# A change to a kernel

A Trainium2 kernel in raw Bass. Each change is traced through the code before it is run; then its result is given, and at the end why.

## The inputs

The reference program's inputs, by name, type and shape:

~~~text
x: float32 [16, 100, 512]
ctx_1024: float32 [16, 361, 256]
L0_xattn_Wq: float32 [512, 2048]
L0_xattn_Wk: float32 [256, 2048]
L0_xattn_Wv: float32 [256, 2048]
L0_xattn_Wo: float32 [2048, 512]
L0_xattn_gq: float32 [128]
L0_xattn_gk: float32 [128]
L0_ffn_w_gate: float32 [2048, 512]
L0_ffn_w_up: float32 [2048, 512]
L0_ffn_w_down: float32 [512, 2048]
~~~

## The kernel

This version passes the check below. Parts that the changes do not touch are left out, as marked.

~~~python
import concourse.bass as bass
from concourse import mybir
from contextlib import ExitStack
F32 = mybir.dt.float32
F32R = mybir.dt.float32r
BF16 = mybir.dt.bfloat16
FP8 = mybir.dt.float8e4
ALU = mybir.AluOpType
ACT = mybir.ActivationFunctionType
AX = mybir.AxisListType
P = 128
B, SQ, DIM = 16, 100, 512
SK, CD = 361, 256
H, D = 16, 128
INNER = H * D
FF = 2048
T = B * SQ
EPS = 1e-5
SKR = 19
SKP = SK + 1
DC, CC, FC = DIM // P, CD // P, FF // P
HG = 4
NG = H // HG
KW = [121, 120, 120]
KO = [0, 121, 241]
QS = 4
GB = 4
GT = GB * SQ
# ... lines 29 to 35 left out
QW32 = P // HG
TILES = -(-T // TT)
LAST_TOK = T - TT
def build(nc, x, ctxT, ctx_k, wq, wk, wv, wo, gq, gk, w_ff, ident_in, had_in, out):
# ... lines 40 to 43 left out
    with ExitStack() as top:
        def sbt(ctx, name, shape, dt=F32):
            return ctx.enter_context(nc.sbuf_tensor(name, shape, dt))
        def sem(name):
            return top.enter_context(nc.semaphore(name))
# ... lines 49 to 53 left out
        ident = sbt(top, "ident", [P, P])
        rq_all = sbt(top, "rq_all", [SQ, B, H])
        neg_half = sbt(top, "neg_half", [P, 1])
        asums = sbt(top, "asums", [P, 3])
# ... lines 58 to 62 left out
        with ExitStack() as ctx:
# ... lines 64 to 74 left out
            queries(nc, sbt, sem, passed, weights, ident, rq_all, neg_half, asums, d_q, x, wq, wk, wv, gq, gk, w_ff,
                    ctxT, ctx_k, ident_in, q_dram)
            attention(nc, sbt, sem, passed, weights, ident, rq_all, neg_half, asums, w127, d_q, d_o, d_first, ctxT, ctx_k, w_ff,
                      q_dram, rk_dram, o_dram, o_in, wt_dram, wo, d_wo, wo_first)
        feed_forward(nc, sbt, sem, passed, ident, neg_half, w127, o_in, d_o, d_first, x, wo, d_wo, wo_first, had_in, o_dram,
                     wt_dram, out)
def due(count):
    return not isinstance(count, int) or count > 0
# ... lines 83 to 86 left out
def query_factors(nc, rq_all, neg_half, g, part):
    rows = rq_all[:, bass.ds(g * GB, GB), 2 * part:2 * part + 2]
    return nc.gpsimd.tensor_tensor(rows, rows, neg_half[0:SQ, :].unsqueeze(2).to_broadcast([SQ, GB, 2]), op=ALU.pow)
def queries(nc, sbt, sem, passed, weights, ident, rq_all, neg_half, asums, d_q, x, wq, wk, wv, gq, gk, w_ff, ctxT,
            ctx_k, ident_in, q_dram):
    wk_hi, wk_lo, wv_sb, sel = (weights[k] for k in ("wk_hi", "wk_lo", "wv", "sel"))
# ... lines 93 to 95 left out
    with ExitStack() as ctx:
        sb = lambda name, shape, dt=F32: sbt(ctx, name, shape, dt)
# ... lines 98 to 110 left out
        sq = sb("sq1", [P, 2, HG, GT])
        ms = sb("ms1", [P, GT])
# ... lines 113 to 126 left out
        p_ss, v_ms, p_rq, v_rq = s("p1_ss"), s("v1_ms"), s("p1_rq"), s("v1_rq")
# ... lines 128 to 144 left out
        def _(sp):
# ... lines 146 to 148 left out
            sp.dma_start(ident[:], ident_in).then_inc(d_id, 16)
# ... lines 150 to 162 left out
            def group(g, last):
                for h in range(H):
# ... lines 165 to 172 left out
                    sp.dma_start(dst, q_out[:, h % QS, :].rearrange("p (b q) -> p b q", q=SQ)).then_inc(d_q[h % QS], 16)
                    if isinstance(g, int) and g == 0:
                        if h in (1, 3):
                            load_piece(4 + h // 2)
                        if h == 9:
                            sp.dma_start(wv_sb[:], wv.rearrange("(c p) n -> p c n", p=P)).then_inc(d_wv, 16)
# ... lines 179 to 184 left out
            for i in range(3):
                sp.dma_start(weights["cK_in"][0:KW[i], i, :], ctx_k[0, KO[i]:KO[i] + KW[i], :]).then_inc(d_cK, 16)
# ... lines 187 to 191 left out
        def _(pool):
            nc.gpsimd.memset(neg_half[:], -0.5).then_inc(g_const, 1)
            nc.gpsimd.memset(sel[:], 0.0).then_inc(g_const, 1)
            pool.wait_ge(g_const, 2)
            nc.gpsimd.memset(sel[:, QW32 - 1:QW32], 1.0).then_inc(g_const, 1)
# ... lines 197 to 218 left out
        def _(pe):
            pe.wait_ge(d_id, 16)
            pe.wait_ge(g_const, 3)
            def transposes(g):
                if due(g * DC):
                    pe.wait_ge(v_xlo, g * DC)
                for b in range(GB):
                    pe.wait_ge(v_xn, g * GB + b + 1)
                    for c in range(DC):
                        last = nc.tensor.transpose(psX[c][:, b * SQ:(b + 1) * SQ], xn[:, b, c * P:(c + 1) * P], ident[0:SQ, 0:SQ])
                    last.then_inc(p_xT, 1)
            def squares(g, k):
                pe.wait_ge(a_q, g * H + k * HG + HG)
                if k == 0:
                    if due(g):
                        pe.wait_ge(v_ms, g)
                for j in range(HG):
                    rows = slice(j * QW32, (j + 1) * QW32)
# ... lines 237 to 239 left out
            def factors(g):
                pe.wait_ge(v_ms, g + 1)
# ... lines 242 to 281 left out
            squares(G - 1, NG - 1)
            factors(G - 1)
        @block.scalar
        def _(act):
            act.wait_ge(g_const, 1)
            nc.scalar.activation(warm[:], neg_half[:], ACT.Copy)
            act.wait_ge(v_gain, 1)
            def split(i):
                act.wait_ge(d_st[i % 2], 16 * (i // 2 + 1))
                nc.scalar.activation(pieces[i][1], staged(i), ACT.Copy).then_inc(a_whi, 1)
            def split_first(k):
                act.wait_ge(d_st[0], 16)
                nc.scalar.activation(pieces[0][1][:, :, halves[k]], staged(0)[:, :, halves[k]], ACT.Copy).then_inc((a_first, a_whi)[k], 1)
            def sum_ff(g, i):
# ... lines 296 to 300 left out
                half = stage[:, c % 2, k * FF // 2:(k + 1) * FF // 2]
                total = nc.scalar.activation(half, half, ACT.Abs, accum_out=asum[:, i:i + 1])
                if k == 1:
                    total.then_inc(used[c % 2], 1)
            def high_xT(g):
                act.wait_ge(p_xT, g * GB + GB)
                for c in range(DC):
# ... lines 308 to 313 left out
                    nc.scalar.activation(xT_hi[:, c, :], psX[c][:, 0:GT], ACT.Copy).then_inc(a_xhi, 1)
            def group(g, first, last):
                for h in range(H):
# ... lines 317 to 325 left out
                    nc.scalar.activation(q_out[:, h % QS, :], psQ[h % 2][:, 0:GT], ACT.Copy, scale=gprod[:])
                    if h % HG == 0 and due(g * NG + h // HG - 1):
                        act.wait_ge(p_ss, g * NG + (h // HG - 1))
                    nc.scalar.activation(sq[:, h // HG % 2, h % HG, :], psQ[h % 2][:, 0:GT], ACT.Square).then_inc(a_q, 1)
# ... lines 330 to 337 left out
            nc.scalar.activation(cT_hi[:, 0, :, 0:SK], cT_in[:], ACT.Copy).then_inc(a_c, 1)
        @block.vector
        def _(dve):
            def split(i):
                dve.wait_ge(a_whi, i + 1)
                nc.vector.tensor_tensor(pieces[i][2], staged(i), pieces[i][1].bitcast(F32),
                                        ALU.subtract).then_inc(used[i % 2], 1)
            def split_first(k):
                dve.wait_ge((a_first, a_whi)[k], 1)
                nc.vector.tensor_tensor(pieces[0][2][:, :, halves[k]], staged(0)[:, :, halves[k]],
                                              pieces[0][1][:, :, halves[k]].bitcast(F32), ALU.subtract).then_inc((v_first, used[0])[k], 1)
            def sum_pieces(g):
                for i in range(2):
                    dve.wait_ge(used[i], g * 2 + 3)
                nc.vector.tensor_reduce(asums[:, bass.ds(g - 1, 1)], asum[:], axis=AX.X, op=ALU.add).then_inc(v_asum, 1)
            def statistics(g, batches):
# ... lines 354 to 360 left out
                if GB - 1 in batches:
                    dve.wait_ge(v_agg, (g + 1) * GB)
                    nc.vector.tensor_scalar(ve[:], mv[:, :, 1], EPS, None, ALU.add).then_inc(v_ve, 1)
            def norm(g, batches):
                dve.wait_ge(g_rstd, g + 1)
                for b in batches:
                    if due((g - 1) * GB + b + 1):
                        dve.wait_ge(p_xT, (g - 1) * GB + b + 1)
                    nc.vector.tensor_scalar(xn[:, b, :], x_in[:, b, :], mv[:, b, 0:1], rstd[:, b:b + 1],
                                            ALU.subtract, ALU.mult).then_inc(v_xn, 1)
            def factors(g):
                dve.wait_ge(p_rq, g + 1)
                nc.vector.tensor_copy(rq_all[:, bass.ds(g * GB, GB), :].rearrange("q b (k j) -> q b k j", k=NG),
                                      psR[0:SQ, :, :].rearrange("q b (j k) -> q b k j", j=HG)[:, :, 0:NG, :]).then_inc(v_rq, 1)
            def mean_squares(g):
                dve.wait_ge(p_ss, (g + 1) * NG)
                dve.wait_ge(p_rq, g)
                nc.vector.tensor_scalar(ms[:], psS[:, 0:GT], D * EPS, None, ALU.add).then_inc(v_ms, 1)
            def low_xT(g):
                for c in range(DC):
                    dve.wait_ge(a_xhi, g * DC + c + 1)
                    nc.vector.tensor_tensor(xT_lo[:, c, :], psX[c][:, 0:GT],
                                            xT_hi[:, c, :].bitcast(F32),
                                            ALU.subtract).then_inc(v_xlo, 1)
# ... lines 385 to 401 left out
            nc.vector.memset(asums[:], 0.0).then_inc(v_asum, 1)
            statistics(0, range(GB))
            dve.wait_ge(d_g, 32)
            nc.vector.tensor_tensor(gprod[:], gqk[:], gk_sb[:], ALU.mult).then_inc(v_gain, 1)
# ... lines 406 to 411 left out
                group(g, False, False)
            group(G - 1, False, True)
            dve.wait_ge(a_c, 1)
            nc.vector.tensor_tensor(cT_lo[:, 0, :, 0:SK], cT_in[:], cT_hi[:, 0, :, 0:SK].bitcast(F32), ALU.subtract)
            mean_squares(G - 1)
            sum_pieces(G - 1)
            factors(G - 1)
def attention(nc, sbt, sem, passed, weights, ident, rq_all, neg_half, asums, w127, d_stored, d_o, d_first, ctxT, ctx_k, w_ff,
# ... lines 420 to 426 stand in the diff
        sb = lambda name, shape, dt=F32: sbt(ctx, name, shape, dt)
        s = sem
        cT_in, cK_in = weights["cT_in"], weights["cK_in"]
        cT_hi, cT_lo, ones = (weights[k] for k in ("cT_hi", "cT_lo", "ones"))
        cK_hi, cK_lo = sb("cK_hi", [P, 2, 3, CD], F32R), sb("cK_lo", [P, 2, 3, CD], F32R)
        q_in = sb("q_in", [P, 2, UQ])
        q_hi, q_lo = sb("q_hi", [P, 2, UQ], F32R), sb("q_lo", [P, 2, UQ], F32R)
        rq = sb("rq", [SQ, 2, HG])
        k_hi, k_lo = sb("k_hi", [P, NG, HG, SKP], F32R), sb("k_lo", [P, NG, HG, SKP], F32R)
        sq = sb("sq2", [P, 2, HG, SKP])
        ms = sb("ms2", [P, SK])
        ms_sp, rk_sp = sb("ms_sp", [HG * SKR, SK // SKR]), sb("rk_sp", [HG * SKR, SK // SKR])
# ... lines 439 to 445 stand in the diff
        wsc = sb("wsc", [P, 3])
        bounds = sb("bounds", [P, 3 * WC, 2])
        bound = sb("bound", [P, 2])
# ... lines 449 to 459 stand in the diff
        a_q, v_q, v_rq = s("a2_q"), s("v2_q"), s("v2_rq")
        p_k, a_k, v_klo = s("p2_k"), s("a2_k"), s("v2_klo")
        p_ss, v_ms, g_rk, g_rq = s("p2_ss"), s("v2_ms"), s("g2_rk"), s("g2_rq")
        p_s, v_max, v_nb, a_ex, v_ri, a_pr = s("p2_s"), s("v2_max"), s("v2_nb"), s("a2_ex"), s("v2_ri"), s("a2_pr")
        p_t, a_pT, v_pT = s("p2_t"), s("a2_pT"), s("v2_pT")
        p_z, a_z, v_z, p_v, a_o = s("p2_z"), s("a2_z"), s("v2_z"), s("p2_v"), s("a2_o")
        p_sum, v_mean, v_bounds, v_bound = (s(n) for n in ("p2_sum", "v2_mean", "v2_bounds", "v2_bound"))
        v_below, v_wt = s("v2_below"), s("v2_wt")
        wo_slots = [w_in[:, 0, :], w_in[:, 1, :], cT_in[:].rearrange("p c k -> p (c k)")[:, 0:DIM],
                    cK_in[:].rearrange("p i c -> p (i c)")[:, 0:DIM]]
        WO_AT = {(UNITS - 2 + i // HG, i % HG): i for i in range(H // 2)}
# ... lines 471 to 473 left out
        def real(i, count):
            return not isinstance(i, int) or 0 <= i < count
        def pipeline(eng, unit):
            def batch(b, par):
                for j in range(NG):
                    unit(b * NG + j, b, j, par)
            for b in range(-1, 4):
                batch(b, b % 2)
            with eng.Fori(2, B // 2 - 1) as pair:
                batch(pair * 2, 0)
                batch(pair * 2 + 1, 1)
            batch(B - 2, 0)
            batch(B - 1, 1)
            for j in range(2):
# ... lines 488 to 493 stand in the diff
        @block.sync
        def _(sp):
            def load_q(u, b, j):
                src = q_dram[bass.ds(held(sp, b), 1), :, j * HG:(j + 1) * HG, :].rearrange("a d h q -> d (a h) q")
                if due(held(sp, u - 1)):
                    sp.wait_ge(v_q, held(sp, u - 1))
                sp.dma_start(q_in[:, j % 2, :].rearrange("p (h q) -> p h q", q=SQ), src).then_inc(d_q[j % 2], 16)
            def load_cT(b):
# ... lines 502 to 506 left out
            def load_cK(b):
                b = held(sp, b)
                src = [ctx_k[bass.ds(b, 1), KO[i]:KO[i] + KW[i], :].rearrange("a k c -> k (a c)") for i in range(3)]
                sp.wait_ge(v_cK, b)
                for i in range(3):
                    sp.dma_start(cK_in[0:KW[i], i, :], src[i]).then_inc(d_cK, 16)
            def spread_rk(u, slot):
# ... lines 514 to 517 left out
                sp.wait_ge(v_ms, done)
                sp.dma_start(ms_sp[:], ms[0:P:QW32, :].rearrange("h (i k) -> h i k", i=SKR)).then_inc(d_ms, 16)
# ... lines 520 to 524 left out
                sp.dma_start(rk[:, slot, :, :].rearrange("p h k -> p (h k)"),
                             rk_dram[slot:slot + 1, :].to_broadcast([SQ, HG * SK])).then_inc(d_rb[slot], 16)
            def store_o(u, b, j):
                tok = held(sp, b * SQ)
                dst = o_dram[j * HG:(j + 1) * HG, :, bass.ds(tok, SQ)].rearrange("h d t -> d h t")
                sp.wait_ge(a_o, held(sp, u + 1))
                apart(sp, sp_passed)
                sp.dma_start(dst, o[:, j % 2, :].rearrange("p (h q) -> p h q", q=SQ)).then_inc(d_o[j % 2], 16)
            def unit(u, b, j, par):
# ... lines 534 to 537 left out
                if isinstance(u, int) and u == -2:
                    for i in range(QS):
                        sp.wait_ge(d_stored[i], 16 * G * H // QS)
                if isinstance(u, int) and u == UNITS - 4:
                    for i in range(2):
                        sp.wait_ge(d_o[i], 16 * NG)
                    sp.dma_start(o_in[:], o_dram[:, :, 0:TT].rearrange("h d t -> d h t")).then_inc(d_first, 16)
                if real(u + 2, UNITS):
                    load_q(u + 2, b + (j + 2) // NG, (j + 2) % NG)
                    spread_rk(u + 2, j % 2)
                if real(u - 2, UNITS):
                    store_o(u - 2, b + (j - 2) // NG, (j - 2) % NG)
                if real(u - 8, CHUNKS):
                    store_w(u - 8, b - 2, j)
                if isinstance(u, int) and u == UNITS - 4:
                    sp.wait_ge(v_wt, CHUNKS)
                    sp.wait_ge(v_cT, B - 1)
                    sp.wait_ge(v_cK, B)
                    for i in range(4):
                        sp.dma_start(wo_slots[i], wo[i * D:(i + 1) * D, :]).then_inc(d_wo[i], 16)
                if isinstance(u, int) and u == UNITS - 2:
                    for i in range(4):
                        sp.wait_ge(g_wlo, i + 1)
                        sp.dma_start(wo_slots[i], wo[(i + 4) * D:(i + 5) * D, :]).then_inc(d_wo[i], 16)
            def store_w(k, piece, j):
                cols = slice(j * DIM // 2, (j + 1) * DIM // 2)
# ... lines 564 to 568 left out
            for i in range(2):
                sp.wait_ge(d_wt[i], 16 * CHUNKS // 2)
        @block.gpsimd
        def _(pool):
            def rms(u, part):
# ... lines 574 to 577 left out
                cols = slice(0, SKR // 2 + 1) if part == 0 else slice(SKR // 2 + 1, SK // SKR)
# ... lines 579 to 581 left out
            def split_wo(i):
                pool.wait_ge(p_k, HEADS)
# ... lines 584 to 586 left out
                nc.gpsimd.tensor_tensor(wo_first[1][:, i, :], wo_slots[i % 4], wo_first[0][:, i, :].bitcast(F32),
                                        op=ALU.subtract).then_inc(g_wlo, 1)
            def unit(u, b, j, par):
                for h in range(HG):
                    if h == 0 and real(u + 1, UNITS):
                        rms(u + 1, 1)
                    if h == 3 and real(u + 2, UNITS):
                        rms(u + 2, 0)
                    if h == 1 and isinstance(u, int) and 0 <= u < H // 2:
                        query_factors(nc, rq_all, neg_half, G - 1, u).then_inc(g_rq, 1)
                    if isinstance(u, int) and (u, h) in WO_AT:
# ... lines 598 to 600 left out
        def _(pe):
            def keys(m, j, h, slot):
                if due(m - 1):
                    pe.wait_ge(v_klo, m - 1)
                n = 0
                for c in range(CC):
                    col = (j * HG + h) * D
                    for w, x in ((wk_hi, cT_hi), (wk_hi, cT_lo), (wk_lo, cT_hi)):
                        last = nc.tensor.matmul(psK[h % 2][:, 0:SKP], w[:, c, col:col + D], x[:, slot, c, :],
                                                start=(n == 0), stop=(n == 3 * CC - 1))
                        n += 1
# ... lines 612 to 622 stand in the diff
                if h == 0:
                    pe.wait_ge(v_q, u + 1)
                pe.wait_ge(v_klo, n + 1)
                if due(n):
                    pe.wait_ge(v_max, n)
                cols = slice(h * SQ, (h + 1) * SQ)
                for i, (w, x) in enumerate(((q_hi, k_hi), (q_hi, k_lo), (q_lo, k_hi))):
# ... lines 630 to 647 stand in the diff
                for i in range(3):
                    for w, x in ((cK_hi, pT_hi), (cK_hi, pT_lo), (cK_lo, pT_hi)):
                        last = nc.tensor.matmul(psZ[c][:, 0:UQ], w[0:KW[i], slot, i, c * P:(c + 1) * P],
# ... lines 651 to 669 stand in the diff
                    m = n + LEAD
                    if real(n, HEADS):
                        scores(n, u, j, h)
                    if real(m, HEADS):
                        jm, hm = ahead(j, h + LEAD)
                        if jm == 0 and hm == 0:
# ... lines 676 to 692 stand in the diff
            def high_cT(b, slot):
                act.wait_ge(d_cT, b * 16)
                if due(b * H - H):
                    act.wait_ge(p_k, b * H - H)
                nc.scalar.activation(cT_hi[:, slot, :, 0:SK], cT_in[:], ACT.Copy).then_inc(a_cT, 1)
            def high_cK(b, slot):
                if due(b * 48):
                    act.wait_ge(d_cK, b * 48)
                if due((b - 1) * NG * CC):
                    act.wait_ge(p_z, (b - 1) * NG * CC)
                for i in range(3):
                    nc.scalar.activation(cK_hi[0:KW[i], slot, i, :], cK_in[0:KW[i], i, :], ACT.Copy).then_inc(a_cK, 1)
            def high_q(u, count, j):
# ... lines 706 to 708 left out
                nc.scalar.activation(q_hi[:, j % 2, :], q_in[:, j % 2, :], ACT.Copy).then_inc(a_q, 1)
            def high_k(m, j, h):
# ... lines 711 to 713 left out
                nc.scalar.activation(k_hi[:, j, h, :], psK[h % 2][:, 0:SKP], ACT.Copy)
            def square_k(m, u, j, h):
                if h == 0:
                    if due(u - 1):
                        act.wait_ge(p_ss, u - 1)
                nc.scalar.activation(sq[:, j % 2, h, :], psK[h % 2][:, 0:SKP], ACT.Square).then_inc(a_k, 1)
            def exponential(n, j, h):
                act.wait_ge(v_nb, n + 1)
                if due(n - 1):
# ... lines 723 to 741 stand in the diff
                if due(u):
                    act.wait_ge(p_v, u)
                nc.scalar.activation(z[:, 0, :], psZ[0][:, 0:UQ], ACT.Copy).then_inc(a_z, 1)
            def copy_o(u, count, j):
# ... lines 746 to 752 stand in the diff
                if due(k - 1):
                    act.wait_ge(v_wt, k - 1)
                if not isinstance(k, int):
                    apart(act, act_passed)
                act.dma_start(w_in[:, j % 2, :], src.rearrange("a p n -> p (a n)")).then_inc(d_w[j % 2], 16)
            def unit(u, b, j, par):
                if real(u - 8, CHUNKS):
                    load_w(u - 8, b - 2, j)
                for h in range(HG):
                    n = u * HG + h
# ... lines 763 to 783 stand in the diff
                        square_k(m, u + (h + LEAD) // HG, jm, hm)
            pipeline(act, unit)
        @block.vector
# ... lines 787 to 793 stand in the diff
                    nc.vector.tensor_scalar(bounds[:, w * WC:(w + 1) * WC, i], wsc[:, w:w + 1].to_broadcast([P, WC]), factor,
                                            None, ALU.mult).then_inc(v_bounds, 1)
            nc.vector.tensor_scalar(w127[:], wsc[:], 1.0 / 127.0, None, ALU.mult).then_inc(v_bounds, 1)
            def load_bound(piece):
                if isinstance(piece, int):
                    dve.wait_ge(v_bounds, 7)
                nc.vector.tensor_copy(bound[:], bounds[:, bass.ds(piece, 1), :].rearrange("p a i -> p (a i)")
                                      ).then_inc(v_bound, 1)
            def round_w(k, piece, j):
# ... lines 803 to 811 left out
                nc.vector.scalar_tensor_tensor(w_out[:, j % 2, :], w_in[:, j % 2, :], bound[:, 0:1], below[:], ALU.is_gt,
                                               ALU.subtract, saturate=False).then_inc(v_wt, 1)
            def low_cT(b, slot):
                dve.wait_ge(a_cT, b)
                nc.vector.tensor_tensor(cT_lo[:, slot, :, 0:SK], cT_in[:], cT_hi[:, slot, :, 0:SK].bitcast(F32),
                                        ALU.subtract).then_inc(v_cT, 1)
            def low_cK(b, slot):
                dve.wait_ge(a_cK, b * 3 + 3)
                for i in range(3):
                    last = nc.vector.tensor_tensor(cK_lo[0:KW[i], slot, i, :], cK_in[0:KW[i], i, :],
                                                   cK_hi[0:KW[i], slot, i, :].bitcast(F32), ALU.subtract)
                last.then_inc(v_cK, 1)
            def low_q(u, b, j):
                dve.wait_ge(a_q, u + 1)
                nc.vector.tensor_tensor(q_lo[:, j % 2, :], q_in[:, j % 2, :], q_hi[:, j % 2, :].bitcast(F32),
                                        ALU.subtract).then_inc(v_q, 1)
                nc.vector.tensor_copy(rq[:, j % 2, :], rq_all[:, bass.ds(b, 1), j * HG:(j + 1) * HG]
                                      .rearrange("p a h -> p (a h)")).then_inc(v_rq, 1)
            def low_k(m, j, h):
                dve.wait_ge(a_k, m + 1)
                nc.vector.tensor_tensor(k_lo[:, j, h, :], psK[h % 2][:, 0:SKP], k_hi[:, j, h, :].bitcast(F32),
                                        ALU.subtract).then_inc(v_klo, 1)
            def mean_squares(u):
# ... lines 835 to 847 stand in the diff
                if due(n - 1):
                    dve.wait_ge(a_pr, n - 1)
                nc.vector.reciprocal(ri[:, k], rs[:, k]).then_inc(v_ri, 1)
            def scale_scores(n, u, b, j, h):
                if h == 0:
                    dve.wait_ge(d_rb[j % 2], (b * 2 + j // 2 + 1) * 16)
                    dve.wait_ge(v_rq, u + 1)
                if due(n - 1):
                    dve.wait_ge(a_ex, n - 1)
                dve.wait_ge(p_s, n + 1)
                apart(dve, dve_passed)
                nc.vector.tensor_tensor_reduce(out=sc[:, h % 2, :], in0=psS[0:SQ, 0:SK], in1=rk[:, j % 2, h, :],
                                               scale=1.0, scalar=-3.0e38, op0=ALU.mult, op1=ALU.max,
                                               accum_out=mx[:, h % 2:h % 2 + 1]).then_inc(v_max, 1)
            def negate_max(n, j, h):
                k = slice(h % 2, h % 2 + 1)
                dve.wait_ge(v_max, n + 1)
                nc.vector.tensor_scalar(nb[:, k], mx[:, k], rq[:, j % 2, h:h + 1], -1.0, ALU.mult,
                                        ALU.mult).then_inc(v_nb, 1)
            def copy_z(u):
                dve.wait_ge(p_z, u * CC + 2)
                if due(u):
                    dve.wait_ge(p_v, u)
                nc.vector.tensor_copy(z[:, 1, :], psZ[1][:, 0:UQ]).then_inc(v_z, 1)
            def unit(u, b, j, par):
                for h in range(HG):
                    n = u * HG + h
# ... lines 875 to 892 stand in the diff
                        low_cK(b + 1, 1 - par)
                    if h == 2 and real(u + 1, UNITS):
# ... lines 895 to 901 stand in the diff
                 wt_dram, out):
    HF = FF // 2
    with ExitStack() as ctx:
        sb = lambda name, shape, dt=F32: sbt(ctx, name, shape, dt)
        s = sem
        HALF = H // 2
        wo_hi, wo_lo = (sb(n, [P, HALF, DIM], F32R) for n in ("wo_hi", "wo_lo"))
        wt = sb("wt", [P, 3, WC, FF], FP8)
        stage = sb("stage3", [P, 2, FF])
        had = sb("had", [P, HC, HB], F32R)
        o_hi, o_lo = sb("o_hi", [P, H, TT], F32R), sb("o_lo", [P, H, TT], F32R)
        x_in, xn, xr = (sb(n, [P, DIM]) for n in ("x_in3", "xn3", "xr"))
        x1 = sb("x1", [P, 3, DIM])
# ... lines 915 to 917 left out
        mx, am, rc, sq = (sb(n, [P, 2]) for n in ("mx3", "am3", "rc3", "sq3"))
        al, ald = sb("al", [P, 2]), sb("ald", [P, 1])
        mag1, mag2 = sb("mag1", [P, DIM]), sb("mag2", [P, FF])
        q1, q1T = sb("q1", [P, DIM], BF16), sb("q1T", [P, DC, TT], BF16)
        q2, q2T = sb("q2", [P, FF], BF16), sb("q2T", [P, FC, TT], BF16)
        sil = sb("sil", [P, 2, DIM])
        hid = stage[:, 0, :].rearrange("p (n j) -> p n j", j=DIM)
        half_rot = stage[:, 1, :].rearrange("p (n j) -> p n j", j=DIM)
        hT_hi, hT_lo = sb("hT_hi", [P, FC, TT], F32R), sb("hT_lo", [P, FC, TT], F32R)
        y = sb("y", [P, DIM])
        ident_b = sb("ident_b", [P, P], BF16)
        warm = sb("warm3", [P, 1])
        psB = ctx.enter_context(nc.psum_tensor("psB", [P, NB, DIM], F32))
        psA = ctx.enter_context(nc.psum_tensor("psA", [P, DIM], F32))
        psF = ctx.enter_context(nc.psum_tensor("psF", [P, DIM], F32))
        psT = [ctx.enter_context(nc.psum_tensor(f"psT{i}", [P, DIM], F32)) for i in range(2)]
# ... lines 934 to 937 left out
        a_o, v_o, g_o = s("a3_o"), s("v3_o"), s("g3_o")
# ... lines 939 to 949 left out
        wo_v = wo.rearrange("(j h d) n -> j d h n", d=D, h=2)
        slots = [place[:, k * HF:(k + 1) * HF] for place in (stage[:, 0, :], mag2) for k in range(2)]
        NO, OH = 4, H // 4
        AHEAD = 6
        sp_passed, pool_passed, pe_passed, dve_passed = (passed[e] for e in ("sp", "pool", "pe", "dve"))
        block = ctx.enter_context(nc.Block())
        def real(t):
            return not isinstance(t, int) or 0 <= t < TILES
# ... lines 958 to 965 left out
        def _(sp):
            def load_o(t, tok):
                src = o_dram[:, :, bass.ds(tok, TT)].rearrange("h d t -> d h t")
                sp.wait_ge(v_o, NO + min(t, 2) - 1 if isinstance(t, int) else NO + 1)
# ... lines 970 to 976 left out
            def start(t):
                return min(t * TT, LAST_TOK) if isinstance(t, int) else t * TT
# ... lines 979 to 986 left out
            def store(t, tok):
                dst = out[bass.ds(tok, TT), :]
                sp.wait_ge(g_y, t + 1 if isinstance(t, int) else sp.snap(t + 1))
# ... lines 990 to 995 left out
            for i in range(2):
                sp.wait_ge(d_stored[i], 16 * B * NG // 2)
# ... lines 998 to 1019 left out
        def _(pool):
# ... lines 1021 to 1025 left out
            def low_o(t):
                pool.wait_ge(a_o, t + NO)
                pool.wait_ge(v_xr, 2 * t)
                nc.gpsimd.tensor_tensor(o_lo[:], o_in[:], o_hi[:].bitcast(F32), op=ALU.subtract).then_inc(g_o, 1)
            def move_residuals(t):
                if due(t + 1):
                    pool.wait_ge(g_y, t + 1)
                pool.wait_ge(v_x1, min(t + 3, TILES) if isinstance(t, int) else t + 3)
# ... lines 1034 to 1038 left out
            def rotate_pair0(t):
# ... lines 1040 to 1043 left out
                for k, op in enumerate((ALU.add, ALU.subtract)):
                    nc.gpsimd.tensor_tensor(dst[:, :, k, :], src[:, :, 0, :], src[:, :, 1, :], op=op).then_inc(g_pair0, 1)
                pool.wait_ge(g_pair0, t * NB + 2)
                for b, op in enumerate((ALU.add, ALU.subtract)):
                    nc.gpsimd.tensor_tensor(hid[:, b, :], half_rot[:, 0, :], half_rot[:, 1, :], op=op).then_inc(g_pair0, 1)
            def rotate_across(t):
                pool.wait_ge(v_pair1, t * 6 + 6)
                pool.wait_ge(g_pair0, t * NB + NB)
                nc.gpsimd.tensor_tensor(half_rot[:, 2:4, :], hid[:, 0:2, :], hid[:, 2:4, :], op=ALU.subtract).then_inc(g_r2, 1)
            def result(t):
                pool.wait_ge(a_y, t + 1)
                pool.wait_ge(g_old, (t + 2) * 2)
                nc.gpsimd.tensor_tensor(y[:], y[:], x1[:, 0, :], op=ALU.add).then_inc(g_y, 1)
# ... lines 1057 to 1195 left out
        def _(act):
            def high_o(t):
                act.wait_ge(d_o, t * 16)
                act.wait_ge(v_o, NO + min(t, 2) - 1 if isinstance(t, int) else NO + 1)
                act.wait_ge(p_out, t)
                nc.scalar.activation(o_hi[:], o_in[:], ACT.Copy).then_inc(a_o, 1)
            def high_hT(t, n):
# ... lines 1203 to 1206 left out
                nc.scalar.activation(hT_hi[:, n * DC:(n + 1) * DC, :].rearrange("p c t -> p (c t)"),
                                     psT[n % 2][:], ACT.Copy).then_inc(a_hT, 1)
            def high_xT(t):
# ... lines 1210 to 1212 left out
                nc.scalar.activation(xT_hi[:].rearrange("p c t -> p (c t)"), psA[:], ACT.Copy).then_inc(a_xT, 1)
            def round1(t):
# ... lines 1215 to 1217 left out
                nc.scalar.activation(mag1[:], psF[:], ACT.Copy, bias=MAGIC, scale=sq[:, 0:1]).then_inc(a_mag[0], 1)
            def round2(t, k):
# ... lines 1220 to 1222 left out
                nc.scalar.activation(mag2[:, k * HF:(k + 1) * HF],
                                     psB[:, k * NB // 2:(k + 1) * NB // 2, :].rearrange("p n j -> p (n j)"), ACT.Copy,
                                     bias=MAGIC, scale=sq[:, 1:2]).then_inc(a_mag[1], 1)
            def copy_q1T(t):
# ... lines 1227 to 1229 left out
                nc.scalar.activation(q1T[:].rearrange("p c t -> p (c t)"), psTb[1][:, 0:DIM], ACT.Copy).then_inc(a_q1T, 1)
            def scale_down(t):
# ... lines 1232 to 1234 left out
                nc.scalar.activation(y[:], psF[:], ACT.Copy, scale=ald[:]).then_inc(a_y, 1)
# ... lines 1236 to 1274 left out
            for k in range(NO):
                heads = slice(k * OH, (k + 1) * OH)
                nc.scalar.activation(o_hi[:, heads, :], o_in[:, heads, :], ACT.Copy).then_inc(a_o, 1)
# ... lines 1278 to 1282 left out
        def _(dve):
            nc.vector.tensor_copy(ident_b[:], ident[:]).then_inc(v_ident, 1)
            for k in range(NO):
                heads = slice(k * OH, (k + 1) * OH)
                dve.wait_ge(a_o, k + 1)
                nc.vector.tensor_tensor(o_lo[:, heads, :], o_in[:, heads, :], o_hi[:, heads, :].bitcast(F32),
                                        ALU.subtract).then_inc(v_o, 1)
            for i in range(PIECES):
                dve.wait_ge(a_w, i + 1)
                heads = slice(2 * i, 2 * i + 2)
                nc.vector.tensor_tensor(wo_lo[:, heads, :].rearrange("p h n -> p (h n)"), slots[i],
                                        wo_hi[:, heads, :].rearrange("p h n -> p (h n)").bitcast(F32),
                                        ALU.subtract).then_inc(v_w, 1)
# ... lines 1296 to 1298 left out
            def low_hT(t, n):
                dve.wait_ge(a_hT, t * NB + n + 1)
                nc.vector.tensor_tensor(hT_lo[:, n * DC:(n + 1) * DC, :].rearrange("p c t -> p (c t)"), psT[n % 2][:],
                                        hT_hi[:, n * DC:(n + 1) * DC, :].rearrange("p c t -> p (c t)").bitcast(F32),
                                        ALU.subtract).then_inc(v_hT, 1)
            def residual(t):
# ... lines 1305 to 1311 left out
                nc.vector.tensor_tensor(x1[:, 2, :], psA[:], x_in[:], ALU.add).then_inc(v_x1, 1)
# ... lines 1313 to 1318 left out
                nc.vector.tensor_scalar(ve[:], mv[:, 1:2], EPS, None, ALU.add).then_inc(v_ve, 1)
            def norm(t):
# ... lines 1321 to 1323 left out
                nc.vector.tensor_scalar(xn[:], x1[:, 2, :], mv[:, 0:1], rstd[:], ALU.subtract, ALU.mult).then_inc(v_xn, 1)
            def rotate_halves(t):
# ... lines 1326 to 1328 left out
                for k, op in enumerate((ALU.add, ALU.subtract)):
                    nc.vector.tensor_tensor(xr[:, k * HB:(k + 1) * HB], xn[:, 0:HB], xn[:, HB:], op).then_inc(v_xr, 1)
            def low_xT(t):
                dve.wait_ge(a_xT, t + 1)
                nc.vector.tensor_tensor(xT_lo[:].rearrange("p c t -> p (c t)"), psA[:],
                                        xT_hi[:].rearrange("p c t -> p (c t)").bitcast(F32), ALU.subtract).then_inc(v_xT, 1)
            def scales(i, t, peaks, n, factor, weight):
# ... lines 1336 to 1341 left out
                nc.vector.tensor_scalar(am[:, c], mx[:, c], norm_n, EPS, ALU.mult, ALU.max).then_inc(v_scale[i], 1)
# ... lines 1343 to 1345 left out
                nc.vector.tensor_scalar(sq[:, c], rc[:, c], 127.0 * norm_n, None, ALU.mult).then_inc(v_scale[i], 1)
                nc.vector.tensor_scalar(factor, weight, am[:, c], None, ALU.mult).then_inc(v_scale[i], 1)
# ... lines 1348 to 1353 left out
            def scales1(t):
# ... lines 1355 to 1359 left out
                scales(0, t, psF[:], DIM, al[:], w127[:, 0:2])
            def scales2(t):
                dve.wait_ge(v_mx4, t * NB + NB)
                dve.wait_ge(a_y, t)
                scales(1, t, mx4[:], FF, ald[:], w127[:, 2:3])
            def to_int(q, mag, count):
                nc.vector.tensor_scalar(q, mag, MAGIC, 127.0, ALU.subtract, ALU.min).then_inc(count, 1)
# ... lines 1367 to 1377 left out
            def hidden(t, j):
# ... lines 1379 to 1384 left out
                nc.vector.scalar_tensor_tensor(hid[:, j, :], psB[:, 2 * (j % 2) + 1, :], al[:, 1:2], sil[:, j % 2, :],
                                               ALU.mult, ALU.mult).then_inc(v_h, 1)
            def rotate_within(t, n):
# ... lines 1388 to 1390 left out
                for k, op in enumerate((ALU.add, ALU.subtract)):
                    nc.vector.tensor_tensor(half_rot[:, n, k * HB:(k + 1) * HB], hid[:, n, 0:HB], hid[:, n, HB:], op
                                            ).then_inc(v_pair1, 1)
            def rotate_pair1(t):
                dve.wait_ge(v_pair1, t * 6 + 4)
                for b, op in enumerate((ALU.add, ALU.subtract)):
                    nc.vector.tensor_tensor(hid[:, 2 + b, :], half_rot[:, 2, :], half_rot[:, 3, :], op).then_inc(v_pair1, 1)
            def rotate_across(t):
                dve.wait_ge(v_pair1, t * 6 + 6)
                dve.wait_ge(g_pair0, t * NB + NB)
                nc.vector.tensor_tensor(half_rot[:, 0:2, :], hid[:, 0:2, :], hid[:, 2:4, :], ALU.add).then_inc(v_r2, 1)
            def step(i):
# ... lines 1403 to 1412 left out
                if isinstance(i, int) and i == -2:
                    dve.wait_ge(a_o, NO + 1)
                    nc.vector.tensor_tensor(o_lo[:], o_in[:], o_hi[:].bitcast(F32), ALU.subtract).then_inc(v_o, 1)
# ... lines 1416 to 1440 left out
def kernel(x, ctx_1024, L0_xattn_Wq, L0_xattn_Wk, L0_xattn_Wv, L0_xattn_Wo, L0_xattn_gq, L0_xattn_gk,
           L0_ffn_w_gate, L0_ffn_w_up, L0_ffn_w_down):
    import numpy as np
    import concourse.bacc as bacc
    from concourse.bass_utils import run_bass_kernel_spmd
    x2 = np.asarray(x).reshape(T, DIM)
    ctx = np.asarray(ctx_1024)
    rows = lambda w: np.asarray(w).T.reshape(4, P, FF)
    down = np.asarray(L0_ffn_w_down).T.reshape(4, 4, P, DIM).transpose(0, 2, 1, 3).reshape(4, P, FF)
    had = np.ones((1, 1), np.float32)
    while had.shape[0] < HB:
        had = np.block([[had, had], [had, -had]])
    arrays = {
        "x": x2, "ctxT": ctx.transpose(0, 2, 1), "ctx_k": ctx, "wq": L0_xattn_Wq, "wk": L0_xattn_Wk, "wv": L0_xattn_Wv,
        "wo": L0_xattn_Wo, "gq": L0_xattn_gq, "gk": L0_xattn_gk,
        "w_ff": np.stack([rows(L0_ffn_w_gate), rows(L0_ffn_w_up), down]),
# ... lines 1457 to 1463 stand in the diff
    r = run_bass_kernel_spmd(nc, [arrays], core_ids=[0])
    return r.results[0]["out"].reshape(B, SQ, DIM)
~~~

## The check

Each version is built for the chip and then run in the instruction-level simulator with its race detector on. The run must end, and the outputs must be finite and agree with the reference within bounds. A version can fail by a data race, a semaphore race, a deadlock, NaN or inf, wrong values, a read of memory that it has not written, or a refusal by the build. The simulator fills memory that was never written with NaN and refuses most reads of bytes that still belong to an earlier tile.

## Change 1, to the kernel above

~~~diff
--- before.py
+++ after.py
@@ -420,7 +420,7 @@
               q_dram, rk_dram, o_dram, o_in, wt_dram, wo, d_wo, wo_first):
     wk_hi, wk_lo, wv_sb, sel = (weights[k] for k in ("wk_hi", "wk_lo", "wv", "sel"))
     UQ = HG * SQ
-    LEAD = 11
+    LEAD = 3 * HG
     HEADS, UNITS = B * H, B * NG
     CHUNKS = 3 * WC * FF // DIM
     with ExitStack() as ctx:
@@ -439,7 +439,7 @@
         rk = sb("rk", [SQ, 2, HG, SK])
         sc = sb("sc", [SQ, 2, SK])
         mx, nb, rs, ri = (sb(n, [SQ, 2]) for n in ("mx", "nb", "rs", "ri"))
-        ex, pr = sb("ex", [SQ, 2, SK]), sb("pr", [SQ, 2, SK])
+        ex, pr = sb("ex", [SQ, 2, SK]), sb("pr", [SQ, HG, SK])
         pT_hi, pT_lo = sb("pT_hi", [P, 2, 3, UQ], F32R), sb("pT_lo", [P, 2, 3, UQ], F32R)
         z = sb("z", [P, CC, UQ])
         o = sb("o", [P, 2, UQ])
@@ -449,11 +449,10 @@
         w_in, below = sb("w_in", [P, 2, DIM]), sb("below", [P, DIM], BF16)
         w_out = sb("w_out", [P, 2, DIM], FP8)
         psK = [ctx.enter_context(nc.psum_tensor(f"psK{i}", [P, 512], F32)) for i in range(2)]
-        psN = ctx.enter_context(nc.psum_tensor("psN", [P, 512], F32))
         psS = ctx.enter_context(nc.psum_tensor("psS2", [P, 512], F32))
-        psP = ctx.enter_context(nc.psum_tensor("psP", [P, 512], F32))
+        psP = ctx.enter_context(nc.psum_tensor("psP", [P, 2, 512], F32))
         psZ = [ctx.enter_context(nc.psum_tensor(f"psZ{i}", [P, 512], F32)) for i in range(CC)]
-        psV = ctx.enter_context(nc.psum_tensor("psV", [P, 512], F32))
+        psNV = ctx.enter_context(nc.psum_tensor("psNV", [P, 512], F32))
         d_cT, d_cK, d_ms, d_rs = s("d2_cT"), s("d2_cK"), s("d2_ms"), s("d2_rs")
         d_q, d_rb = ([s(f"d2_{n}{i}") for i in range(2)] for n in ("q", "rb"))
         a_cT, v_cT, a_cK, v_cK, v_zero = s("a2_cT"), s("v2_cT"), s("a2_cK"), s("v2_cK"), s("v2_zero")
@@ -488,6 +487,8 @@
                 unit(UNITS + j, B, j, 0)
         def first_batch(b):
             return isinstance(b, int) and b == 0
+        def two_heads(pT, j, half):
+            return pT[0:KW[0], j % 2, :, 2 * half * SQ:(2 * half + 2) * SQ].rearrange("p i (k q) -> p k i q", k=2)
         def ahead(j, h):
             return divmod((j * HG + h) % H, HG)
         block = ctx.enter_context(nc.Block())
@@ -612,11 +613,11 @@
                 last.then_inc(p_k, 1)
             def squares(u, j):
                 pe.wait_ge(a_k, u * HG + HG)
-                if due(u):
-                    pe.wait_ge(v_ms, u)
+                if due(u - 4):
+                    pe.wait_ge(a_o, u - 4)
                 for h in range(HG):
                     rows = slice(h * QW32, (h + 1) * QW32)
-                    last = nc.tensor.matmul(psN[rows, 0:SKP], sel[:, QW32 - 1:2 * QW32 - 1], sq[:, j % 2, h, :],
+                    last = nc.tensor.matmul(psNV[rows, 0:SKP], sel[:, QW32 - 1:2 * QW32 - 1], sq[:, j % 2, h, :],
                                             start=True, stop=True, tile_position=(0, h * QW32))
                 last.then_inc(p_ss, 1)
             def scores(n, u, j, h):
@@ -630,18 +631,19 @@
                     last = nc.tensor.matmul(psS[0:SQ, 0:SKP], w[:, j % 2, cols], x[:, j, h, :],
                                             start=(i == 0), stop=(i == 2))
                 last.then_inc(p_s, 1)
-            def transposes(n, h):
-                pe.wait_ge(a_pr, n + 1)
-                if due(n):
-                    pe.wait_ge(v_pT, n)
-                if isinstance(n, int) and n == 0:
+            def transposes(pair, half):
+                pe.wait_ge(a_pr, pair * 2 + 2)
+                if due(pair):
+                    pe.wait_ge(v_pT, pair)
+                if isinstance(pair, int) and pair == 0:
                     pe.wait_ge(v_zero, 1)
-                for i in range(3):
-                    last = nc.tensor.transpose(psP[0:KW[i], i * SQ:(i + 1) * SQ],
-                                               pr[:, h % 2, KO[i]:KO[i] + KW[i]], ident[0:SQ, 0:SQ])
+                for k in range(2):
+                    for i in range(3):
+                        last = nc.tensor.transpose(psP[0:KW[i], k, i * SQ:(i + 1) * SQ],
+                                                   pr[:, 2 * half + k, KO[i]:KO[i] + KW[i]], ident[0:SQ, 0:SQ])
                 last.then_inc(p_t, 1)
             def gather(u, j, slot, c):
-                pe.wait_ge(v_pT, u * HG + HG)
+                pe.wait_ge(v_pT, u * 2 + 2)
                 if due(u):
                     pe.wait_ge(v_z if c else a_z, u)
                 n = 0
@@ -651,19 +653,16 @@
                                                 x[0:KW[i], j % 2, i, :], start=(n == 0), stop=(n == 8))
                         n += 1
                 last.then_inc(p_z, 1)
-            def values(u, j, heads):
-                for h in heads:
-                    if h == 0:
-                        pe.wait_ge(a_z, u + 1)
-                        pe.wait_ge(v_z, u + 1)
-                        if due(u):
-                            pe.wait_ge(a_o, u)
+            def values(u, j):
+                pe.wait_ge(a_z, u + 1)
+                pe.wait_ge(v_z, u + 1)
+                pe.wait_ge(v_ms, min(u + 5, UNITS) if isinstance(u, int) else u + 5)
+                for h in range(HG):
                     col = (j * HG + h) * D
                     for c in range(CC):
-                        last = nc.tensor.matmul(psV[:, h * SQ:(h + 1) * SQ], wv_sb[:, c, col:col + D],
+                        last = nc.tensor.matmul(psNV[:, h * SQ:(h + 1) * SQ], wv_sb[:, c, col:col + D],
                                                 z[:, c, h * SQ:(h + 1) * SQ], start=(c == 0), stop=(c == CC - 1))
-                    if h == HG - 1:
-                        last.then_inc(p_v, 1)
+                last.then_inc(p_v, 1)
             def unit(u, b, j, par):
                 for h in range(HG):
                     n = u * HG + h
@@ -676,17 +675,19 @@
                             if due(b + 1):
                                 pe.wait_ge(v_cT, b + 1)
                         keys(m, jm, hm, 1 - par if j * HG + h + LEAD >= H else par)
-                    if real(n - 2, HEADS):
-                        transposes(n - 2, (h - 2) % HG)
                     if (h + LEAD) % HG == 0 and real(u + (h + LEAD) // HG - 1, UNITS):
                         squares(u + (h + LEAD) // HG - 1, (j + (h + LEAD) // HG - 1) % NG)
-                    if h < 2 and real(u - 2, UNITS):
-                        values(u - 2, (j - 2) % NG, (2 * h, 2 * h + 1))
-                    if h >= 2 and real(u - 1, UNITS):
-                        if j == 1 and h == 2:
+                    if h == 0 and real(u - 1, UNITS):
+                        transposes(u * 2 - 1, 1)
+                    if h == 2 and real(u, UNITS):
+                        transposes(u * 2, 0)
+                    if h == 2 and real(u - 2, UNITS):
+                        values(u - 2, (j - 2) % NG)
+                    if h % 2 == 1 and real(u - 1, UNITS):
+                        if j == 1 and h == 1:
                             pe.wait_ge(v_cK, b + 1)
-                        gather(u - 1, (j - 1) % NG, par if j else 1 - par, h - 2)
-            nc.tensor.matmul(psV[:, 0:3], ones[:], asums[:], start=True, stop=True).then_inc(p_sum, 1)
+                        gather(u - 1, (j - 1) % NG, par if j else 1 - par, h // 2)
+            nc.tensor.matmul(psZ[0][:, 0:3], ones[:], asums[:], start=True, stop=True).then_inc(p_sum, 1)
             pipeline(pe, unit)
         @block.scalar
         def _(act):
@@ -723,19 +724,18 @@
                     act.wait_ge(a_pr, n - 1)
                 nc.scalar.activation(ex[:, h % 2, :], sc[:, h % 2, :], ACT.Exp, bias=nb[:, h % 2:h % 2 + 1],
                                      scale=rq[:, j % 2, h:h + 1], accum_out=rs[:, h % 2:h % 2 + 1]).then_inc(a_ex, 1)
-            def normalise(n, h):
+            def normalise(n, u, h):
                 act.wait_ge(v_ri, n + 1)
-                if due(n - 1):
-                    act.wait_ge(p_t, n - 1)
-                nc.scalar.activation(pr[:, h % 2, :], ex[:, h % 2, :], ACT.Copy, scale=ri[:, h % 2:h % 2 + 1]
+                if due(u * 2 - 1 + h // 2):
+                    act.wait_ge(p_t, u * 2 - 1 + h // 2)
+                nc.scalar.activation(pr[:, h, :], ex[:, h % 2, :], ACT.Copy, scale=ri[:, h % 2:h % 2 + 1]
                                      ).then_inc(a_pr, 1)
-            def high_pT(n, u, j, h):
-                act.wait_ge(p_t, n + 1)
-                if h == 0:
+            def high_pT(pair, u, j, half):
+                act.wait_ge(p_t, pair + 1)
+                if half == 0:
                     if due((u - 1) * CC):
                         act.wait_ge(p_z, (u - 1) * CC)
-                nc.scalar.activation(pT_hi[0:KW[0], j % 2, :, h * SQ:(h + 1) * SQ],
-                                     psP[0:KW[0], 0:3 * SQ].rearrange("p (i q) -> p i q", q=SQ),
+                nc.scalar.activation(two_heads(pT_hi, j, half), psP[0:KW[0], :, 0:3 * SQ].rearrange("p k (i q) -> p k i q", q=SQ),
                                      ACT.Copy).then_inc(a_pT, 1)
             def copy_z(u):
                 act.wait_ge(p_z, u * CC + 1)
@@ -746,7 +746,7 @@
                 act.wait_ge(p_v, u + 1)
                 if due(count):
                     act.wait_ge(d_o[j % 2], count)
-                nc.scalar.activation(o[:, j % 2, :], psV[:, 0:UQ], ACT.Copy).then_inc(a_o, 1)
+                nc.scalar.activation(o[:, j % 2, :], psNV[:, 0:UQ], ACT.Copy).then_inc(a_o, 1)
             def load_w(k, piece, j):
                 piece = piece if isinstance(piece, int) else act.snap(piece)
                 src = w_ff.rearrange("w c p n -> (w c) p n")[bass.ds(piece, 1), :, j * DIM:(j + 1) * DIM]
@@ -763,21 +763,23 @@
                     m = n + LEAD
                     jm, hm = ahead(j, h + LEAD)
                     if real(n - 1, HEADS):
-                        normalise(n - 1, (h - 1) % HG)
+                        normalise(n - 1, u if h else u - 1, (h - 1) % HG)
+                    if h == 1 and real(u - 1, UNITS):
+                        high_pT(u * 2 - 1, u - 1, (j - 1) % NG, 1)
+                    if h == 3 and real(u, UNITS):
+                        high_pT(u * 2, u, j, 0)
                     if j == 0 and h == 1 and real(b + 1, B) and not first_batch(b + 1):
                         high_cT(b + 1, 1 - par)
                     if j == 2 and h == 0 and real(b + 1, B):
                         high_cK(b + 1, 1 - par)
-                    if h == 1 and real(u + 1, UNITS):
+                    if h == 2 and real(u + 1, UNITS):
                         high_q(u + 1, (b * 2 + (j + 1) // 2 + 1) * 16, (j + 1) % NG)
-                    if h == 2 and real(u - 2, UNITS):
+                    if h == 3 and real(u - 2, UNITS):
                         copy_o(u - 2, (b * 2 + (j - 2) // 2) * 16, (j - 2) % NG)
                     if h == 3 and real(u - 1, UNITS):
                         copy_z(u - 1)
                     if real(m, HEADS):
                         high_k(m, jm, hm)
-                    if real(n - 2, HEADS):
-                        high_pT(n - 2, u + (h - 2) // HG, (j + (h - 2) // HG) % NG, (h - 2) % HG)
                     if real(n, HEADS):
                         exponential(n, j, h)
                     if real(m, HEADS):
@@ -787,7 +789,7 @@
         def _(dve):
             nc.vector.memset(psP[:], 0.0).then_inc(v_zero, 1)
             dve.wait_ge(p_sum, 1)
-            nc.vector.tensor_scalar(wsc[:], psV[:, 0:3], 1.0 / (DIM * FF), EPS, ALU.mult, ALU.max).then_inc(v_mean, 1)
+            nc.vector.tensor_scalar(wsc[:], psZ[0][:, 0:3], 1.0 / (DIM * FF), EPS, ALU.mult, ALU.max).then_inc(v_mean, 1)
             dve.wait_ge(v_mean, 1)
             for w in range(3):
                 for i, factor in enumerate((0.5, -0.5)):
@@ -835,13 +837,11 @@
                 dve.wait_ge(p_ss, u + 1)
                 if due(u * 16):
                     dve.wait_ge(d_ms, u * 16)
-                nc.vector.tensor_scalar(ms[:], psN[:, 0:SK], 1.0 / D, EPS, ALU.mult, ALU.add).then_inc(v_ms, 1)
-            def low_pT(n, j, h):
-                dve.wait_ge(a_pT, n + 1)
-                nc.vector.tensor_tensor(pT_lo[0:KW[0], j % 2, :, h * SQ:(h + 1) * SQ],
-                                        psP[0:KW[0], 0:3 * SQ].rearrange("p (i q) -> p i q", q=SQ),
-                                        pT_hi[0:KW[0], j % 2, :, h * SQ:(h + 1) * SQ].bitcast(F32),
-                                        ALU.subtract).then_inc(v_pT, 1)
+                nc.vector.tensor_scalar(ms[:], psNV[:, 0:SK], 1.0 / D, EPS, ALU.mult, ALU.add).then_inc(v_ms, 1)
+            def low_pT(pair, j, half):
+                dve.wait_ge(a_pT, pair + 1)
+                nc.vector.tensor_tensor(two_heads(pT_lo, j, half), psP[0:KW[0], :, 0:3 * SQ].rearrange("p k (i q) -> p k i q", q=SQ),
+                                        two_heads(pT_hi, j, half).bitcast(F32), ALU.subtract).then_inc(v_pT, 1)
             def invert_sum(n, h):
                 k = slice(h % 2, h % 2 + 1)
                 dve.wait_ge(a_ex, n + 1)
@@ -875,18 +875,19 @@
                     m = n + LEAD
                     if real(n - 1, HEADS):
                         invert_sum(n - 1, (h - 1) % HG)
-                    if h == 2 and real(u + 2, UNITS):
+                    if h == 1 and real(u + 2, UNITS):
                         mean_squares(u + 2)
                     if h == 0 and real(u - 2, UNITS):
                         copy_z(u - 2)
                     if real(n, HEADS):
                         scale_scores(n, u, b, j, h)
-                    if real(n, HEADS):
                         negate_max(n, j, h)
                     if real(m - 1, HEADS):
                         low_k(m - 1, *ahead(j, h + LEAD - 1))
-                    if real(n - 2, HEADS):
-                        low_pT(n - 2, (j + (h - 2) // HG) % NG, (h - 2) % HG)
+                    if h == 1 and real(u - 1, UNITS):
+                        low_pT(u * 2 - 1, (j - 1) % NG, 1)
+                    if h == 3 and real(u, UNITS):
+                        low_pT(u * 2, j, 0)
                     if j == 0 and h == 2 and real(b + 1, B) and not first_batch(b + 1):
                         low_cT(b + 1, 1 - par)
                     if j == 2 and h == 1 and real(b + 1, B):
@@ -895,7 +896,7 @@
                         low_q(u + 1, b + (j + 1) // NG, (j + 1) % NG)
                     if j == 0 and h == 1 and real(b - 2, 3 * WC):
                         load_bound(b - 2)
-                    if h == 3 and real(u - 8, CHUNKS):
+                    if h == 0 and real(u - 8, CHUNKS):
                         round_w(u - 8, b - 2, j)
             pipeline(dve, unit)
 def feed_forward(nc, sbt, sem, passed, ident, neg_half, w127, o_in, d_stored, d_first, x, wo, d_wo, wo_first, had_in, o_dram,
@@ -1457,7 +1458,7 @@
         "ident": np.eye(P, dtype=np.float32), "had": had,
     }
     arrays = {"in_" + k: np.ascontiguousarray(v) for k, v in arrays.items()}
-    nc = bacc.Bacc("TRN2", target_bir_lowering=False, num_devices=1)
+    nc = bacc.Bacc("TRN2", target_bir_lowering=False, num_devices=1, dynamic_dma_scratch_size=512)
     args = [nc.dram_tensor(k, a.shape, F32, kind="ExternalInput").ap() for k, a in arrays.items()]
     out = nc.dram_tensor("out", [T, DIM], F32, kind="ExternalOutput").ap()
     build(nc, *args, out)
~~~

### Trace

1. Hunks in the diff's order.
- `LEAD` goes 11 to 12 (`3 * HG`). This moves `keys`, `high_k`, `square_k`, `low_k` and `squares` relative to `scores`.
- `pr` grows from 2 slots to `HG` slots.
- PSUM: `psN` and `psV` merge into `psNV`; `psP` becomes `[P, 2, 512]`.
- `two_heads` view added for `pT_hi`/`pT_lo`.
- PE: `squares` waits `a_o`; `transposes` works per pair of heads; `gather` waits `u * 2 + 2`; `values` does four heads in one call and waits `v_ms`; the order inside `unit` changes; the `asums` product goes to `psZ[0]`.
- ACT: `normalise`, `high_pT` and `copy_o` change; `high_q` moves to h=2, `copy_o` to h=3.
- DVE: memset of the larger `psP`; `wsc` reads `psZ[0]`; `mean_squares` moves to h=1; `low_pT` works per pair; `round_w` moves from h=3 to h=0.
- Builder: `dynamic_dma_scratch_size=512`.

2. PSUM space. `psK` takes 2 banks, `psS2` 1, `psP` 2 (each `[k]` is 512 fp32, one bank), `psZ` 2, `psNV` 1. That is 8 of the 8 banks which the Trainium skill's PSUM page gives per partition, so they fit. `pr` adds 2 × 361 × 4 = 2888 bytes per partition; the scratch argument is lowered in the same change. The full SBUF total cannot be formed from the printed lines.

3. Do `squares` and `values` collide in `psNV`? In unit u, PE issues `squares(u+2)` at h=0, DVE reads it in `mean_squares(u+2)` at h=1 (`v_ms` becomes u+3), and PE issues `values(u-2)` at h=2 after `v_ms >= (u-2)+5 = u+3`. ACT reads it in `copy_o(u-2)` at h=3 (`a_o` becomes u-1). The next `squares(u+3)` waits `a_o >= u-1`. First trips: `squares(4)` at u=2 has `due(0)` false, but `values(0)` comes later in that same unit; `squares(5)` at u=3 waits `a_o >= 1`. Last trip: `values(63)` waits `min(68, 64) = 64`, which is reached. The alternation holds.

4. `LEAD` = 12, first trips. At u=-3, h=0, m=0 and j=1: `1*4+0+12 = 16 >= H`, slot `1 - par` with par=1, so slot 0, batch 0. `keys(m)` waits `v_klo >= m-1`, so `low_k(m-2)` has left `psK[m%2]`. `squares(0)` comes at u=-2, h=0 and needs `a_k >= 4`, given by `square_k(3)` at u=-3, h=3. `high_k`'s reuse wait on `k_hi` is in left-out lines, so it cannot be checked here.

5. Pair transposes, middle trip u=5. PE h=2 `transposes(10, 0)` waits `a_pr >= 12` wait value 10*2+2 = 22, meaning heads 20 and 21: the right figure is 22, and the 12 is a slip. ACT does `normalise(20)` at h=1 and `normalise(21)` at h=2. At h=0 of unit 6, `transposes(11, 1)` waits 24, given by `normalise(23)` at ACT unit 6, h=0. `pr` reuse: `normalise(20)` waits `p_t >= 9`, pair 8 (heads 16, 17) having read slots 0 and 1; `normalise(22)` waits 10 for pair 9. `psP` reuse waits `v_pT >= pair`. All counts agree.

6. Can PE, ACT and DVE lock over the pairs? PE h=1 `gather(u-1, c=0)` waits `v_pT >= 2u`, which is `low_pT(2u-1)` on DVE at h=1. That needs `high_pT(2u-1)` at ACT h=1, before ACT's `high_k`, and needs `p_t >= 2u` from PE h=0. DVE's own items before it at h=1 are `invert_sum`, `mean_squares(u+2)` (`p_ss` from PE h=0), `scale_scores` (PE `scores` at h=1, before `gather`), `negate_max` (after `scale_scores` on DVE itself) and `low_k(m-1)` (ACT h=0). No cycle appears. ACT `copy_z(u-1)` at h=3 needs the gather at h=1; PE `values(u-2)` at h=2 needs DVE `copy_z(u-2)` at h=0.

7. `psZ[0]` for `asums`: PE writes columns 0:3, DVE reads them after `p_sum`, then waits `v_mean`. The first `gather(0)` waits `v_pT >= 2`, DVE increments issued after that wait, so the overwrite comes later. The memset of both `psP` banks covers rows 120 and up, and `v_zero` guards the first transpose.

8. `round_w` at h=0: what does it read, and is that written yet? The printed body ends with `bound[:, 0:1]` as scalar operand. The only printed writer is `load_bound`, whose copy ends in `.then_inc(v_bound, 1)`. Its call is `if j == 0 and h == 1 and real(b - 2, 3 * WC): load_bound(b - 2)`. The changed call is `if h == 0 and real(u - 8, CHUNKS): round_w(u - 8, b - 2, j)`.
   Trip b=2, j=0, u=8 (unrolled, since `range(-1, 4)` covers b=2): at h=0 the trip issues `round_w(0, 0, 0)`; only at h=1 does it issue `load_bound(0)`. At b=1, `real(-1, ...)` is false, so no earlier `load_bound` exists. Before the change `round_w` stood at h=3, after the load at h=1. So the order is inverted on the one DVE queue.

9. What does that inversion do? `v_bound` is incremented in `load_bound`, and no printed line waits on it. The only consumer of `bound` is `round_w`, whose opening lines 803 to 811 are left out. The VectorE page says a same-engine read-after-write, with exactly such a `[P,1]` scalar operand, needs a semaphore, so the place for the `v_bound` wait is there. With a wait for piece+1 = 1 at u=8, h=0, DVE stops on an increment that its own later instruction at h=1 would make; VectorE's queue is strict FIFO. Then `v_max` stays short, PE stops at `scores`, and ACT at `exponential`. Without such a wait the read would meet never-written `bound`, or on later pieces the previous piece's threshold. Either way nothing in the printed code repairs it.

10. Remaining places. `high_q` at h=2 for unit u+1 precedes `low_q(u+1)` on DVE, and PE needs `v_q` only at the next unit. `copy_o` at h=3 precedes SP's `store_o`. `two_heads` slices `2*half*SQ` to `+2*SQ` and orders `p k i q`, matching the `psP` view, with 4 dims on both sides. VectorE takes one PSUM tensor there, within the one-input limit.

11. Weighing. The shared bank, the pairs and the lead close. The moved `round_w` does not: it comes before the `load_bound` of its own piece on one in-order engine, certain on every schedule at u=8. The forecast is a hang on `v_bound`; a read of unwritten `bound` would be next, should the unseen lines hold no wait.

Verdict before the run: it deadlocks (chance of passing: 4 in 100).

### Result

The version deadlocked.

~~~text
DeadlockException: Deadlock detected!
simulate(): machine quiescent with 6 timeline(s) still parked — deadlock:
  Core 0: DVE waits for an instruction of its own.
  The program has branches, so an instruction said to be still to come may never run.
  Core 0: DVE is stuck at I-9370 (TensorScalarPtr, kernel.py:811): v2_bound (Sem192) is 0 and must be >= 1. DVE I-9391 (TensorCopy, kernel.py:802) would add 1, but comes 13 instructions after this wait, on the same engine; 3 more instructions would add to it.
  Core 0: PL is stuck at I-2747 (EventSemaphore, just before kernel.py:581): d2_ms (Sem154) is 160 and must be >= 176. SP I-2041 (DMACopy, kernel.py:520) would add 16, but SP is stuck at it; 21 more instructions would add to it.
  Core 0: PE is stuck at I-3850 (EventSemaphore, just before kernel.py:652): v2_pT (Sem183) is 15 and must be >= 16. DVE I-9389 (TensorTensor, kernel.py:843) would add 1, but comes 12 instructions after I-9370, where DVE is stuck; 48 more instructions would add to it.
  Core 0: ACT is stuck at I-7079 (EventSemaphore, just before kernel.py:731): v2_ri (Sem179) is 32 and must be >= 33. DVE I-9376 (Reciprocal, kernel.py:850) would add 1, but comes 4 instructions after I-9370, where DVE is stuck; 95 more instructions would add to it.
  Core 0: SP is stuck at I-2041 (DMACopy, kernel.py:520): v2_ms (Sem172) is 10 and must be >= 11. DVE I-9379 (TensorScalarPtr, kernel.py:840) would add 1, but comes 6 instructions after I-9370, where DVE is stuck; 21 more instructions would add to it.
~~~

## Trying a fix

Steps 8 and 9 found it: DVE at I-9370 needs v2_bound >= 1, which I-9391 in load_bound would add 13 instructions later. The repair must issue each piece's load before its first round_w; h == 0 does that and keeps the earlier rounding.

~~~diff
--- before.py
+++ after.py
@@ -895,5 +895,5 @@
                     if h == 2 and real(u + 1, UNITS):
                         low_q(u + 1, b + (j + 1) // NG, (j + 1) % NG)
-                    if j == 0 and h == 1 and real(b - 2, 3 * WC):
+                    if j == 0 and h == 0 and real(b - 2, 3 * WC):
                         load_bound(b - 2)
                     if h == 0 and real(u - 8, CHUNKS):
~~~

Within h == 0 the load_bound call stands above round_w, so v_bound is raised before its wait, and the four round_w calls of the previous piece still precede the overwrite of bound. No buffer or count grows. The remaining risk is a second fault after u = 8, in the loop or the tail, that the hang hid, or a left-out wait that depended on the old position; the printed counts for the shared bank and the pairs close. Chance of passing: 88 in 100.

The patched version passed the check.

The printed order puts each load before its `round_w`, and the run found no second fault in the simulator; the patched version was not run on a chip. The patch cures the fault and adds no wait. `round_w` stays at `h == 0`; only `load_bound` moves up from `h == 1`. Putting `round_w` at a later head, below the load, would also mend this order. No run tested the change's other hunks alone.

## Why change 1 failed

VectorE is a strict FIFO, as the Trainium skill's PSUM and TensorE pages say, so an instruction that waits on its own engine must stand after the one that makes the increment. Before the change `round_w` stood at `h == 3`, after the load at `h == 1` of the same unit, and that alone protected it. A chip would hang too (not run).

The trace in hindsight. Steps 8 and 9 decided it: `round_w` issued before its own `load_bound` at unit 8.

Step 5's "waits `a_pr >= 12`" is false; 10*2+2 is 22, as the same sentence goes on to say. Step 9's "PE stops at `scores`, and ACT at `exponential`" is false. `scale_scores(32)` and `negate_max(32)` precede the stuck instruction, so `v_max` is 33 and `scores(33)` passes. PE parks in `gather(7)` and ACT in `normalise(32)`.

The `v_bound` wait itself was inferred from left-out lines; the message confirms it with value 1. The run of the patched version shows, for the simulator, that the shared bank, the pairs and step 4's unseen `k_hi` wait hold together; it tested none of them alone.

To carry over. When a consumer or its producer is moved to another slot of a per-engine schedule, check on the first trip and on the later ones that every increment which the consumer's waits need from the same in-order engine is still issued before it.
